# A change to a kernel

A Trainium2 kernel in raw Bass. Each change is traced through the code before it is run; then its result is given, and at the end why.

## The inputs

From the reference program:

~~~python
kernel_name = 'mk_gnn_resnorm_d2_gnn_r8_156d92'
~~~

The reference program's inputs, by name, type and shape:

~~~text
x: float32 [6250, 128]
src: int32 [106250]
dst: int32 [106250]
L0_gnn_W_in: float32 [128, 256]
L0_gnn_b_in: float32 [256]
L0_gnn_router_W: float32 [3, 512, 8]
L0_gnn_router_b: float32 [3, 8]
L0_gnn_weak_W: float32 [3, 4, 256, 256]
L0_gnn_weak_b: float32 [3, 4, 256]
L0_gnn_strong_W1: float32 [3, 4, 256, 512]
L0_gnn_strong_b1: float32 [3, 4, 512]
L0_gnn_strong_W2: float32 [3, 4, 512, 256]
L0_gnn_strong_b2: float32 [3, 4, 256]
L0_gnn_conf_W: float32 [3, 256, 1]
L0_gnn_conf_b: float32 [3, 1]
L0_gnn_W_out: float32 [256, 128]
L0_gnn_b_out: float32 [128]
L1_gnn_W1: float32 [128, 128]
L1_gnn_a_src1: float32 [4, 32]
L1_gnn_a_dst1: float32 [4, 32]
L1_gnn_b1: float32 [128]
L1_gnn_W2: float32 [128, 128]
L1_gnn_a_src2: float32 [1, 128]
L1_gnn_a_dst2: float32 [1, 128]
L1_gnn_b2: float32 [128]
~~~

## The kernel

This version passes the check below. Parts that the changes do not touch are left out, as marked.

~~~python
import concourse.bass as bass
from concourse import mybir
from contextlib import ExitStack
F32 = mybir.dt.float32
BF16 = mybir.dt.bfloat16
I32 = mybir.dt.int32
U32 = mybir.dt.uint32
ALU = mybir.AluOpType
ACT = mybir.ActivationFunctionType
AX = mybir.AxisListType
P = 128
N = 6250
E = 106250
# ... lines 14 to 18 left out
IN, H, LAYERS = 128, 256, 3
LOOPS = 3750
NW, NS = 4, 4
NE = NW + NS
HEADS, HID = 4, 32
HC = HID + 1
GW = HEADS * HC + HEADS
SLOTS = 4
RING = 32
UNITS = RING // SLOTS
GSLOTS = 8
GUNITS = RING // GSLOTS
LEAST = 8
RUN = 64
COLS = GROUPS * RUN + RUN
MROW = 4 + RUN
HP = H + 1
SMAX = E + GROUPS * LEAST + 4 * RING
# ... lines 37 to 39 left out
GBATCH = 7
# ... lines 41 to 43 left out
TEAM = 4
TEAMS = GROUPS // TEAM
# ... lines 46 to 48 left out
SOON = (BATCHES - LATE_TEAMS) * TEAM
BLANK = SOON * P
CELL = 40
# ... lines 52 to 63 stand in the diff
PIECES = sum(len(pieces_of(b)) for b in range(GBATCHES))
LOWEST = -1.5e38
DUMMY_SCORE = -1.0e38
EPS_LN = 1e-5
EPS_GAT = 1e-16
def w(eng, sem, value):
    if not (isinstance(value, int) and value <= 0):
        eng.wait_ge(sem, value)
def gnn_kernel(nc, x, src, dst, W_in, b_in, router_W, router_b, weak_W, weak_b, strong_W1, strong_b1,
# ... lines 73 to 75 left out
    with ctx:
        def sb(name, shape, dt=F32):
            return ctx.enter_context(nc.sbuf_tensor(name, shape, dt))
        def sem(name):
            return ctx.enter_context(nc.semaphore(name))
# ... lines 81 to 101 left out
        ring = sb("ring", [P, RING, HP])
        spots = sb("spots", [P, 2 * RING], I32)
        stage = sb("stage", [P, 2, RING], I32)
        slot_at = sb("slot_at", [P, GROUPS + 1], I32)
        unit_at = sb("unit_at", [P, GROUPS + 1], I32)
# ... lines 107 to 127 left out
        iota = sb("iota", [P, P])
        iota_b = sb("iota_b", [P, P], BF16)
        ident = sb("ident", [P, P])
        ones_b = sb("ones_b", [P, P], BF16)
# ... lines 132 to 138 stand in the diff
        z_at = d_at + GROUPS * P // 2
        hist = wbuf[0:GROUPS, z_at:z_at + 3 * P].rearrange("p (a n) -> p a n", n=P)
        row_pre = sb("row_pre", [GROUPS, 1])
# ... lines 142 to 146 left out
        kmax = sb("kmax", [GROUPS, 1])
# ... lines 148 to 154 left out
        room_x = [x_flat[:, i * TEAM * H:(i + 1) * TEAM * H] for i in range(6)]
        own_logit = room_x[0][:, 0:GROUPS * (NE + 1)].rearrange("p (g e) -> p g e", e=NE + 1)
        agg4, scaled_a, scaled_b, scaled_c = (room_x[i].rearrange("p (j n) -> p j n", n=H) for i in (1, 3, 4, 5))
        x_ring = ring[:].rearrange("p a n -> p (a n)")[:, RING * HP - GROUPS * IN:RING * HP].rearrange("p (g n) -> p g n", n=IN)
        state_t = room_x[2].rearrange("p (k n) -> p k n", k=2)
        turn_cols = room_x[0][:, 448:448 + KEPT].bitcast(I32)
# ... lines 161 to 176 stand in the diff
        long_dummy = sb("long_dummy", [P, 1], I32)
        long_meta = sb("long_meta", [P, 2], I32)
        rt_w = sb("rt_w", [P, LAYERS, 4, NE + 1])
# ... lines 180 to 191 left out
        h_flat = h_team_t[:].rearrange("p k n -> p (k n)")
        early_sum = h_flat.rearrange("p (j n) -> p j n", n=H)
        part = sb("part", [P, H])
# ... lines 195 to 200 stand in the diff
        prep_room = weak[1][:].rearrange("p e n -> p (e n)")
        iota_i = prep_room[:, 0:P].bitcast(I32)
        row_i = prep_room[:, P:2 * P].bitcast(I32)
# ... lines 204 to 241 left out
        gates = sb("gates", [P, TEAM, NE])
# ... lines 243 to 255 left out
        ps_weak = [bank("ps_weak_a"), bank("ps_weak_b")]
        ps_gate = bank("ps_gate")
        ps_wide = ctx.enter_context(nc.psum_tensor("ps_wide", [P, 3 * 512], F32))
        ps_moe, ps_tr, ps_sum = (ps_wide[:, i * 512:(i + 1) * 512] for i in range(3))
# ... lines 260 to 262 left out
        wide = ps_wide[:, 512:3 * 512]
        s_const, s_ints, s_par, s_xin, s_dummy, s_wts = (sem(n) for n in (
            "s_const", "s_ints", "s_par", "s_xin", "s_dummy", "s_wts"))
        s_1h, s_hist, s_tot, s_pre, s_off, s_offT, s_rows, s_first, s_next = (sem(n) for n in (
            "s_1h", "s_hist", "s_tot", "s_pre", "s_off", "s_offT", "s_rows", "s_first", "s_next"))
        s_weak_parts, s_in_parts, s_longstage = sem("s_weak_parts"), sem("s_in_parts"), sem("s_longstage")
        s_blank, s_blanked, s_place, places_kept = sem("s_blank"), sem("s_blanked"), sem("s_place"), sem("places_kept")
        row_landed = [sem(f"row_landed{c}") for c in range(-(-GROUPS // DCHUNK))]
        s_bkt, s_bsum, s_bscan, s_below, s_base, s_own, s_rank, s_meta, s_scat, s_perm = (sem(n) for n in (
            "s_bkt", "s_bsum", "s_bscan", "s_below", "s_base", "s_own", "s_rank", "s_meta", "s_scat", "s_perm"))
        s_runs, s_hperm, s_degp, s_degT, s_kmax, s_cumP, s_cum, s_compact, s_slots, s_slotst, s_slotst_rest, s_long, s_longrun, s_longst = (sem(n) for n in (
            "s_runs", "s_hperm", "s_degp", "s_degT", "s_kmax", "s_cumP", "s_cum", "s_compact", "s_slots",
            "s_slotst", "s_slotst_rest", "s_long", "s_longrun", "s_longst"))
        s_xT, s_xTs, s_h0, s_h0s, s_h0st, s_prep, s_prepP = (sem(n) for n in (
            "s_xT", "s_xTs", "s_h0", "s_h0s", "s_h0st", "s_prep", "s_prepP"))
        gathered = [sem(f"gathered{u}") for u in range(UNITS)]
        ggathered = [sem(f"ggathered{u}") for u in range(GUNITS)]
        garrived, gring_free = sem("garrived"), sem("gring_free")
# ... lines 281 to 288 stand in the diff
            "lgT_ready", "lgT_copied", "logits_ready", "logits_copied", "top_ready", "exp_ready", "gates_ready"))
        w1_ready, relu_ready, w2_ready, mo_copied, mo_added = (sem(n) for n in (
            "w1_ready", "relu_ready", "w2_ready", "mo_copied", "mo_added"))
        weak_ready, weak_copied, weak_added, h_done = sem("weak_ready"), sem("weak_copied"), sem("weak_added"), sem("h_done")
        s_parts, s_strong_parts = sem("s_parts"), sem("s_strong_parts")
        hout_ready, houtT_ready, houtT_copied, b_out_ready, z_ready, var_ready, rstd_ready = (sem(n) for n in (
            "hout_ready", "houtT_ready", "houtT_copied", "b_out_ready", "z_ready", "var_ready", "rstd_ready"))
        x1_ready, x1T_ready, x1T_copied, row_ready, row_done = (sem(n) for n in (
            "x1_ready", "x1T_ready", "x1T_copied", "row_ready", "row_done"))
        shift_ready, p_ready, neg_ready, nexp_ready, z_done = (sem(n) for n in (
            "shift_ready", "p_ready", "neg_ready", "nexp_ready", "z_done"))
        s_out, x_kept = sem("s_out"), sem("x_kept")
        x_landed = [sem(f"x_landed{c}") for c in range(4)]
        block = ctx.enter_context(nc.Block())
        n_par = [0]
        def span_of(eng, g, table):
            return (eng.value_load(table[0:1, bass.ds(g, 1)], min_val=0, max_val=SMAX),
                    eng.value_load(table[0:1, bass.ds(g + 1, 1)], min_val=1, max_val=SMAX))
# ... lines 307 to 311 left out
        def _(sp):
# ... lines 313 to 327 left out
            with nc.allow_non_contiguous_dma(reason="a few columns of weights"):
# ... lines 329 to 337 left out
                for k, (a_s, a_d) in enumerate(((a_src1, a_dst1), (a_src2, a_dst2))):
                    for h in range(HEADS):
                        rows = slice(HID * h, HID * h + HID) if k == 0 else slice(0, P)
# ... lines 341 to 344 left out
            for i, t in enumerate(hidden_tab):
                row = BLANK if i else DUMMY
                sp.dma_start(t[row:row + 1, 0:H], dummy_row[:, :]).then_inc(s_dummy, 16)
            sp.dma_start(hidden_tab[0][DUMMY:DUMMY + 1, H:HP], blank_place[:, :].bitcast(F32)).then_inc(s_dummy, 16)
# ... lines 349 to 379 left out
            for r in range(LAYERS + 2):
# ... lines 381 to 387 left out
                def load(m, half, table=table):
                    at = m * RING if table is not place_tab or r >= LAYERS else m * RING - apart * FIRST_CALL
# ... lines 390 to 462 left out
        def _(pool):
# ... lines 464 to 470 left out
            nc.gpsimd.memset(in_parts, 0.0)
            nc.gpsimd.memset(ident[:], 0.0)
            nc.gpsimd.memset(tri[:], 1.0)
# ... lines 474 to 480 stand in the diff
            nc.gpsimd.affine_select(out=ident[:], in_=ident[:], compare_op=ALU.not_equal, fill=1.0,
                                    base=0, pattern=[[-1, P]], channel_multiplier=1)
            nc.gpsimd.affine_select(out=tri[:], in_=tri[:], compare_op=ALU.is_gt, fill=0.0,
# ... lines 484 to 491 stand in the diff
            nc.gpsimd.tensor_copy(tri_b[:], tri[:])
            nc.gpsimd.iota(nodes, pattern=[[P, GROUPS]], base=0, channel_multiplier=1)
            nc.gpsimd.iota(row_i[:], pattern=[[0, P]], base=0, channel_multiplier=1)
# ... lines 495 to 501 left out
            for c in range(len(row_landed)):
                pool.wait_ge(s_first, c + 1)
                for g in range(c * DCHUNK, min(c * DCHUNK + DCHUNK, GROUPS)):
                    pool.indirect_dma_start(out=run_raw[:, g, :], out_offset=None, in_=src.rearrange("(a e) -> a e", a=1),
                                            in_offset=bass.IndirectOffsetOnAxis(ap=meta[:, g, 1:2], axis=1))\
                        .then_inc(gathered[UNITS - 1] if g < SLOTS else s_runs, 16)
            pool.wait_ge(gathered[UNITS - 1], 16 * SLOTS)
            pool.wait_ge(s_runs, 16 * (GROUPS - SLOTS))
# ... lines 510 to 520 left out
            with pool.If(most > RUN):
# ... lines 522 to 524 left out
                with pool.Fori(0, GROUPS) as g:
                    c0, c1 = span_of(pool, g, cum_full)
# ... lines 527 to 529 left out
                    with pool.Fori(c0, c1) as c:
# ... lines 531 to 547 left out
                        with nc.allow_non_contiguous_dma(reason="one column"):
                            pool.dma_start(slot_tab[:, bass.ds(c, 1)], long_raw[:]).then_inc(s_longst, 16)
# ... lines 550 to 560 left out
            for r in range(LAYERS + 2):
# ... lines 562 to 589 left out
                rows = hidden_rows if r < LAYERS else attention_rows
# ... lines 591 to 624 left out
        def _(dve):
# ... lines 626 to 815 left out
            def compact(g):
                at = dve.value_load(cum_at[0:1, bass.ds(g, 1)], min_val=0, max_val=COLS - RUN)
# ... lines 818 to 829 left out
            def note_places(r, u):
                if r == 0:
                    nc.vector.tensor_copy(spots[:, bass.ds((u % (2 * UNITS)) * SLOTS, SLOTS)],
                                          ring[:, bass.ds((u % UNITS) * SLOTS, SLOTS), H].bitcast(I32))
            wide_s = wide.rearrange("p (s n) -> p s n", n=H)
            def sum_units(r, first, last, begun, ended):
                def rows(u):
# ... lines 837 to 849 stand in the diff
                    note_places(r, u)
                    nc.vector.tensor_tensor(wide_s, wide_s, rows(u), ALU.add).then_inc(ring_free, 1)
                dve.drain()
                dve.wait_ge(arrived, last + 1)
# ... lines 854 to 856 left out
            def add_slots(o):
                return nc.vector.tensor_reduce(o, wide.rearrange("p (s n) -> p n s", n=H), AX.X, ALU.add)
            def mean_of(g, n, j):
                nc.vector.scalar_tensor_tensor(wide[:, 0:H], h_res[:, bass.ds(g, 1), :].rearrange("p a n -> p (a n)"), self_on[:, bass.ds(g, 1)],
                                               wide[:, 0:H], ALU.mult, ALU.add)
                dve.drain()
                add_slots(part[:])
                dve.drain()
# ... lines 865 to 900 stand in the diff
                dve.drain()
# ... lines 902 to 924 stand in the diff
                    if i < CELL // 8 - 1:
# ... lines 926 to 968 stand in the diff
                dve.drain()
                nc.vector.tensor_tensor(turn_cols, turn_cols, kept_cols[:, 0:KEPT], ALU.subtract)
                dve.drain()
                nc.vector.scalar_tensor_tensor(turn_cols, turn_cols, turn_f, kept_cols[:, 0:KEPT], ALU.mult, ALU.add)
                dve.drain().then_inc(turned, 1)
                return dve.value_load(apart_i[0:1, 0:1], min_val=0, max_val=1)
            def fill_up(r):
                with dve.Fori(units_before(r) + (apart * LEAD if r else 0) + used, all_of * (r + 1) + (apart * (LEAD * r) if r else 0)) as q:
                    dve.wait_ge(arrived, q + 1)
# ... lines 978 to 980 left out
                    dve.sem_inc(ring_free, 1)
            def team_of(q, size):
                return h_res[:, bass.ds(q * TEAM, size), :]
            def add_strong(r, q, s, size):
                n = q + r * BATCHES
                dve.drain()
                dve.wait_ge(mo_copied, n * 2 * NS + (2 * s + 2))
                hq = team_of(q, size)
# ... lines 989 to 1003 stand in the diff
                nc.vector.tensor_tensor(logit[:, 0:size, :], logit[:, 0:size, :], own_logit[:, bass.ds(q * TEAM, size), :], ALU.add)
                dve.drain()
                nc.vector.tensor_scalar(ex_in[:, 0:size, 1], logit[:, 0:size, NE], -1.0, None, ALU.mult)
# ... lines 1007 to 1014 left out
            def weigh_experts(r, q, size):
# ... lines 1016 to 1033 left out
                nc.vector.tensor_tensor(gates[:, 0:size, :], gate_ab[:, 0, 0:size, :], gate_ab[:, 1, 0:size, :], ALU.add).then_inc(gates_ready, 1)
            def of_batch(b):
                return range(b * BATCH, min(b * BATCH + BATCH, GROUPS))
            def residual(b):
# ... lines 1038 to 1040 left out
                else:
                    dve.wait_ge(x_landed[(b - 2) // 3], 16 * (3 * BATCH if b < TEAMS - 1 else 1 + BATCH))
# ... lines 1043 to 1051 left out
            def variances(first, last):
                dve.drain()
                nc.vector.tensor_scalar(ln_r[:, 0, first:last], ln_mv[:, first:last, 1], EPS_LN, None, ALU.add).then_inc(var_ready, 1)
            def normalize(b):
                if b == 0:
                    dve.wait_ge(rstd_ready, 1)
                for g in of_batch(b):
                    nc.vector.tensor_scalar(x_ring[:, g, :], x_ring[:, g, :], ln_mv[:, g, 0:1], ln_r[:, 2, g:g + 1],
                                            ALU.subtract, ALU.mult).then_inc(x1_ready, 1)
# ... lines 1061 to 1095 stand in the diff
                    step(q, TEAM, TEAM)
# ... lines 1097 to 1105 stand in the diff
                if r == LAYERS - 1:
# ... lines 1107 to 1114 stand in the diff
            variances(EARLY, GROUPS)
            for b in range(2, TEAMS - 1):
                normalize(b)
# ... lines 1118 to 1132 left out
            for k in range(2):
                r = LAYERS + k
                def lay_out():
                    dve.wait_ge(row_done, (k + 1) * GROUPS)
                    target = ad[k][:].unsqueeze(2).to_broadcast([P, GROUPS, GSLOTS, HEADS])
                    plain, last, first = (h_res[:, :, c * GSLOTS * HEADS:(c + 1) * GSLOTS * HEADS].rearrange("p g (s h) -> p g s h", h=HEADS)
# ... lines 1139 to 1168 left out
                def weigh(count, unit, g, frees=True):
# ... lines 1170 to 1173 left out
                    last = nc.vector.tensor_tensor(terms[:, 0:GSLOTS, :, :], rows_of(unit)[:, :, 0:HEADS * HC].rearrange("p s (h c) -> p s h c", c=HC),
# ... lines 1175 to 1179 left out
                base = gall_of * k
# ... lines 1181 to 1214 left out
                def groups(first, last):
                    with dve.Fori(first, last) as g:
                        c0, c1 = span_of(dve, g, gunit_at)
                        turn(c0, g)
                        units(c0, c1, g)
                def finish(b):
# ... lines 1221 to 1232 left out
                    rows = y.rearrange("p (j n) -> p j n", n=P)
# ... lines 1234 to 1259 left out
                for b in range(GBATCHES):
                    nxt = (b + 1) * GBATCH
                    groups(b * GBATCH + 1, nxt)
                    if nxt < GROUPS:
                        c0, c1 = span_of(dve, nxt, gunit_at)
# ... lines 1265 to 1276 left out
        def _(act):
# ... lines 1278 to 1291 left out
            def natural_h(b):
                for half in range(2):
                    g = b * BATCH + 2 * half
                    n = min(2, GROUPS - g)
                    if n > 0:
                        act.wait_ge(s_h0, b * 2 + half + 1)
                        nc.scalar.activation(h_res[:, g:g + n, :].rearrange("p j n -> p (j n)"), ps_w1[half][:, 0:n * H], ACT.Copy).then_inc(s_h0s, 1)
# ... lines 1299 to 1304 left out
            with act.Fori(0, GROUPS // 2) as i:
                at = act.value_load(cum_at[0:1, bass.ds(i * 2 + 1, 1)], min_val=0, max_val=COLS - RUN)
                act.wait_ge(s_compact, i * 2 + 2)
                nc.scalar.activation(slots_sb[:, bass.ds(at, RUN)], run_raw[:, bass.ds(i * 2 + 1, 1), :].rearrange("p a k -> p (a k)"),
                                     ACT.Copy).then_inc(s_compact, 1)
# ... lines 1310 to 1316 left out
            def own_take(r, q):
                n, size = q + r * BATCHES, min(TEAM, GROUPS - q * TEAM)
                act.wait_ge(own_made, n + 1)
                nc.scalar.activation(own_logit[:, q * TEAM:q * TEAM + size, :],
                                     ps_mo[q % 2][:, 0:size * 16].rearrange("p (j e) -> p j e", e=16)[:, :, 0:NE + 1], ACT.Copy).then_inc(own_taken, 1)
            def take_agg_t(r, q, size, k):
                n = q + r * BATCHES
                act.wait_ge(tr_ready, n * 2 + (k + 1))
                nc.scalar.activation(agg_team_t[:, k, 0:size * P], ps_w1[k][:, 0:size * P], ACT.Copy).then_inc(tr_copied, 1)
            def logits_t(r, q, size):
                act.wait_ge(lgT_ready, q + (r * BATCHES + 1))
                nc.scalar.activation(logit_t[:, 0:size * P], ps_weak[0][0:NE + 1, 0:size * P], ACT.Identity, bias=rt_bias[:, r:r + 1]).then_inc(lgT_copied, 1)
            def logits(r, q, size):
                n = q + r * BATCHES
                act.wait_ge(logits_ready, n + 1)
# ... lines 1332 to 1337 left out
            def relu(r, q, size, s):
                n = q + r * BATCHES
                w(act, w2_ready, n * 2 * NS + 2 * (s - 1))
                for c in range(4):
                    k = (r * NS + s) * 4 + c
                    act.wait_ge(w1_ready, n * 16 + (s * 4 + c + 1))
                    nc.scalar.activation(strong[s % 2][:, c, 0:size * P], ps_w1[c % 2][:, 0:size * P], ACT.Relu, bias=b1_t[:, k:k + 1]).then_inc(relu_ready, 1)
# ... lines 1345 to 1353 left out
            def weak_relu(r, q, size, j):
                n = q + r * BATCHES
                act.wait_ge(gates_ready, n + 1)
                w(act, weak_added, n * TEAM + (j - 1 if j != 1 else 0))
# ... lines 1358 to 1364 stand in the diff
                act.wait_ge(h_done, q + (r * BATCHES + 1))
                nc.scalar.activation(scaled_d[:, 0:size, :], h_res[:, bass.ds(q * TEAM, size), :], ACT.Copy).then_inc(hout_ready, 1)
            def keep_state(r, q, size, late=False):
                act.wait_ge(h_done, q + (r * BATCHES + 1))
                act.dma_start(rows_of_team(hidden_tab[r + 1], q, size), h_res[:, bass.ds(q * TEAM, size), :])\
                    .then_inc(table_late if late else table_early, 16)
            def take_state_t(q, size):
                for k in range(2):
                    act.wait_ge(houtT_ready, q * 2 + (k + 1))
                    nc.scalar.activation(state_t[:, k, 0:size * P], ps_w1[k][:, 0:size * P], ACT.Copy).then_inc(houtT_copied, 1)
            def take_z(q, size):
                act.wait_ge(b_out_ready, q + 1)
# ... lines 1377 to 1383 stand in the diff
                        take_agg_t(r, q, size, k)
                    soon = after < TEAM and r < LAYERS - 1
                    if soon:
                        keep_state(r, q - 1, TEAM, late=after == 0)
# ... lines 1388 to 1393 stand in the diff
                    scale_strong(r, q, size, 0)
                    if tail and r == LAYERS - 1:
                        take_state(r, q - 1, TEAM)
                    elif tail and not soon:
                        keep_state(r, q - 1, TEAM)
                    relu(r, q, size, 2)
                    if size > 1:
                        weak_relu(r, q, size, 1)
                    scale_strong(r, q, size, 1)
                    if tail and r == LAYERS - 1:
                        take_state_t(q - 1, TEAM)
                    relu(r, q, size, 3)
                    if size > 1:
                        weak_relu(r, q, size, 2)
                    scale_strong(r, q, size, 2)
                    if tail and r == LAYERS - 1:
                        take_z(q - 1, TEAM)
                    if size > 1:
                        weak_relu(r, q, size, 3)
# ... lines 1413 to 1420 left out
                step(0, TEAM, TEAM, False)
                with act.Fori(1, TEAMS - 1 if r else TURN_AT) as q:
                    step(q, TEAM, TEAM)
                if r == 0:
# ... lines 1425 to 1431 stand in the diff
                step(TEAMS - 1, TEAM, 1)
                step(TEAMS, 1, 0)
                scale_strong(r, TEAMS, 1, NS - 1)
                if r < LAYERS - 1:
                    keep_state(r, TEAMS, 1, late=True)
            def all_rstd(count, first, last):
# ... lines 1438 to 1440 left out
                nc.scalar.activation(ln_r[:, 2, first:last], ln_r[:, 1, first:last], ACT.Exp, scale=-0.5).then_inc(rstd_ready, 1)
            def batch_operand(b):
                n = min(BATCH, GROUPS - b * BATCH)
                act.wait_ge(x1T_ready, b * BATCH + n)
                nc.scalar.activation(h_team_t[:, b % 2, 0:n * P], ps_team[b % 2][:, 0:n * P], ACT.Copy).then_inc(x1T_copied, n)
# ... lines 1446 to 1472 left out
            def weights(k, b):
# ... lines 1474 to 1478 left out
                first = seen + turns_until(b * GBATCH) if b else seen
# ... lines 1480 to 1485 left out
            def table_operands(b):
                act.wait_ge(x1T_ready, GROUPS + (b + 1) * GBATCH)
                nc.scalar.activation(y_t[:, 0:4 * P], ps_w1[0][:], ACT.Copy)
                nc.scalar.activation(y_t[:, 4 * P:GBATCH * P], ps_w1[1][:, 0:(GBATCH - 4) * P], ACT.Copy).then_inc(x1T_copied, GBATCH)
# ... lines 1490 to 1517 left out
        def _(pe):
            mm = nc.tensor.matmul
# ... lines 1520 to 1620 left out
            def turn_logits(r, q, size):
# ... lines 1622 to 1624 left out
                last.then_inc(logits_ready, 1)
# ... lines 1626 to 1654 left out
            def turn_state(q, done, size, relus):
                pe.wait_ge(hout_ready, done + 1)
# ... lines 1657 to 1661 left out
            def project(done, size):
                pe.wait_ge(houtT_copied, done * 2 + 2)
                for j in range(size):
                    o = ps_w1[0][:, j * IN:(j + 1) * IN]
                    mm(o, ones_row[:], b_out_r[:], start=True, stop=False)
                    for k in range(2):
                        last = mm(o, state_t[:, k, j * P:(j + 1) * P], w_out[:, k, :], start=False, stop=k == 1)
# ... lines 1669 to 1681 stand in the diff
                        if s == NS - 1 and projects:
                            pe.wait_ge(houtT_copied, q * 2)
                        strong_first(r, q, size, s)
                        second(r, q, size, s - 1)
                        if s == 2 and projects:
                            turn_state(q, q - 1, TEAM, 12)
                        if s == NS - 1 and projects:
                            pe.wait_ge(relu_ready, q * 16 + (r * BATCHES * 16 + 16))
                            project(q - 1, TEAM)
                        if s < size:
                            weak_experts(r, q, size, s)
                    if projects:
                        pe.wait_ge(z_ready, q)
# ... lines 1695 to 1701 left out
                        own_turn(r, q + 1)
                    own_logits(r, q)
                pe.wait_ge(own_copied, 2 * BATCHES * (r + 1))
# ... lines 1705 to 1720 stand in the diff
                second(r, TEAMS, 1, NS - 1)
            turn_state(TEAMS, TEAMS, 1, 16)
            project(TEAMS, 1)
# ... lines 1724 to 1733 left out
            def batch_rows(b):
# ... lines 1735 to 1738 left out
                for j in range(n):
                    o = (ps_w1, ps_weak)[b % 2][j // 2][:, j % 2 * (P + 2 * HEADS):(j % 2 + 1) * (P + 2 * HEADS)]
                    mm(o, h_team_t[:, b % 2, j * P:(j + 1) * P], gat_w[0][:], start=True, stop=True).then_inc(row_ready, 1)
# ... lines 1742 to 1785 left out
~~~

## The check

Each version is built for the chip and then run in the instruction-level simulator with its race detector on. The run must end, and the outputs must be finite and agree with the reference within bounds. A version can fail by a data race, a semaphore race, a deadlock, NaN or inf, wrong values, a read of memory that it has not written, or a refusal by the build. The simulator fills memory that was never written with NaN and refuses most reads of bytes that still belong to an earlier tile. The race detector takes semaphore waits and drains, with what follows from them, as order. Queue order serves between TensorE's matmuls and transposes, except in the row-tile case below; on another engine it does not order a compute instruction's write after an earlier compute instruction's read, whatever the distance. It also counts as data races, when nothing orders them, two engines on one PSUM bank and 32-partition quadrant, reads included; two matmuls from different row tiles of one tiling mode into one bank and quadrant; and two Pool instructions in which different Q7 cores both read or both write the same 16 partitions, the cores being counted from each operand's start partition. A wait on an engine's compute instruction covers its earlier compute instructions. Most reads of SBUF or PSUM bytes last written under another tensor's name are refused, padding included.

## Change 1, to the kernel above

~~~diff
--- before.py
+++ after.py
@@ -52,12 +52,14 @@
 KEPT = 224
 FIRST_CALL = 2 * RING
 LEAD = FIRST_CALL // SLOTS
+EARLY_W = (24, 16, 12, 12)
+EARLY_FROM = tuple(sum(EARLY_W[:j]) for j in range(5))
 SROWS = 64
 SCOLS = ET // SROWS
 DCHUNK = 13
 EARLY_X = 6
 EARLY = (TEAMS - 1) * TEAM
-TURN_AT = 6
+TURN_AT, TURN_DONE = 6, 9
 def pieces_of(b):
     groups = range(b * GBATCH, (b + 1) * GBATCH)
     return [(q, [g for g in groups if g // TEAM == q]) for q in sorted({g // TEAM for g in groups})]
@@ -132,7 +134,6 @@
         ones_row = sb("ones_row", [1, P])
         dummy_score = sb("dummy_score", [1, HEADS])
         blank_place = sb("blank_place", [1, 1], I32)
-        above = sb("above", [TEAM, 13])
         apart_i = sb("apart_i", [1, 1], I32)
         bias_all = sb("bias_all", [P, 2, LAYERS * NW * H // P])
         bias_parts_all = sb("bias_parts_all", [P, 3, 2, LAYERS * NW * H // P], BF16)
@@ -161,16 +162,13 @@
         kept_cols = room_x[0][:, 448 + KEPT:448 + 2 * KEPT + FIRST_CALL].bitcast(I32)
         cells, sorted_f, cell_on = (room_x[2][:, i * TEAM * CELL:(i + 1) * TEAM * CELL].rearrange("p (j n) -> p j n", n=CELL) for i in range(3))
         sorted_i = room_x[2][:, 480:680].bitcast(I32)
-        wide4, late4 = room_x[2][:, 680:684], room_x[2][:, 684:688]
-        most_late, spare_w, late_w, early_w, over = (room_x[2][0:TEAM, 688 + i:689 + i] for i in range(5))
-        part_at, part_cut, part_unit = (room_x[2][:, 696 + 9 * i:705 + 9 * i].bitcast(I32) for i in range(3))
-        part_cut_f = room_x[2][:, 723:732]
-        part_before = room_x[2][:, 732:768].rearrange("p (a s) -> p a s", s=SLOTS)
-        near = room_x[2][0:1, 768:773].bitcast(I32)
-        early_len, late_from = (room_x[2][0:1, 776 + 4 * i:780 + 4 * i].bitcast(I32) for i in range(2))
-        turn_ok, turn_f = room_x[2][:, 784:788], room_x[2][:, 788:789]
-        plain_at, parts_gap = (room_x[2][:, 792 + 9 * i:801 + 9 * i] for i in range(2))
-        window_at = room_x[2][0:1, 812:821].bitcast(I32)
+        wide4, late4, early_f = (room_x[2][:, 680 + 5 * i:685 + 5 * i] for i in range(3))
+        lack4, turn_f, most_w = room_x[2][:, 696:700], room_x[2][:, 700:701], room_x[2][:, 701:702]
+        part_at, part_cut, part_unit = (room_x[2][:, 704 + 5 * i:709 + 5 * i].bitcast(I32) for i in range(3))
+        part_cut_f = room_x[2][:, 720:725]
+        part_before = room_x[2][:, 728:748].rearrange("p (a s) -> p a s", s=SLOTS)
+        near, late_to = (room_x[2][0:1, 748 + 5 * i:753 + 5 * i].bitcast(I32) for i in range(2))
+        lacks, lack_n = room_x[2][:, 760:761].bitcast(BF16)[:, 0:1], room_x[2][:, 761:762]
         long_off = sb("long_off", [P, 2])
         long_idx = sb("long_idx", [P, 1], I32)
         long_raw = sb("long_raw", [P, 1], I32)
@@ -195,6 +193,7 @@
         agg_flat = agg_team_t[:].rearrange("p k n -> p (k n)")
         strong = [sb(f"strong{i}", [P, 4, TEAM * P]) for i in range(2)]
         weak = [sb(f"weak{i}", [P, NW, H]) for i in range(2)]
+        weak_terms = [t[:].rearrange("p e n -> p (e n)").rearrange("p (n e) -> p n e", e=NW) for t in weak]
         scaled_d = sb("scaled_d", [P, TEAM, H])
         scaled = [scaled_a, scaled_b, scaled_c, scaled_d]
         from_cur = sb("from_cur", [P, SLOTS])
@@ -281,8 +280,8 @@
         staged = [sem(f"staged{h}") for h in range(2)]
         half_begun, arrived, ring_free, table_done, table_early, table_late = (sem(n) for n in (
             "half_begun", "arrived", "ring_free", "table_done", "table_early", "table_late"))
-        s_rowno, turn_loaded, late_counted, late_turned, late_known, parts_placed, turned, turn_kept = (sem(n) for n in (
-            "s_rowno", "turn_loaded", "late_counted", "late_turned", "late_known", "parts_placed", "turned", "turn_kept"))
+        s_rowno, turn_loaded, late_counted, lack_known, turned, turn_kept = (sem(n) for n in (
+            "s_rowno", "turn_loaded", "late_counted", "lack_known", "turned", "turn_kept"))
         agg_ready, tr_ready, tr_copied = sem("agg_ready"), sem("tr_ready"), sem("tr_copied")
         own_turned, own_copied, own_made, own_taken = sem("own_turned"), sem("own_copied"), sem("own_made"), sem("own_taken")
         lgT_ready, lgT_copied, logits_ready, logits_copied, top_ready, exp_ready, gates_ready = (sem(n) for n in (
@@ -474,7 +473,6 @@
             nc.gpsimd.memset(ones_b[:], 1.0)
             nc.gpsimd.memset(up_one, 0.0)
             nc.gpsimd.memset(wrap, 0.0)
-            nc.gpsimd.memset(above[:], 1.0)
             nc.gpsimd.memset(ones_row[:], 1.0)
             pool.drain().then_inc(s_prep, 1)
             nc.gpsimd.tensor_copy(iota[:], iota_i[:])
@@ -484,8 +482,6 @@
                                     base=0, pattern=[[1, P]], channel_multiplier=-1)
             nc.gpsimd.affine_select(out=up_one, in_=up_one, compare_op=ALU.not_equal, fill=1.0,
                                     base=-1, pattern=[[-1, P]], channel_multiplier=1)
-            nc.gpsimd.affine_select(out=above[:], in_=above[:], compare_op=ALU.is_gt, fill=0.0,
-                                    base=-TEAM, pattern=[[1, 13]], channel_multiplier=-1)
             nc.gpsimd.memset(wrap[0:1, P - 1:P], 1.0)
             pool.drain()
             nc.gpsimd.tensor_copy(iota_b[:], iota[:])
@@ -837,13 +833,11 @@
                     return ring[:, bass.ds((u % UNITS) * SLOTS, SLOTS), 0:H]
                 def slot(u, b):
                     return ring[:, bass.ds((u % UNITS) * SLOTS + b, 1), 0:H].rearrange("p s n -> p (s n)")
-                nc.vector.tensor_scalar(from_cur[:], begun, -1.0, 1.0, ALU.mult, ALU.add)
                 dve.drain()
                 dve.wait_ge(arrived, first + 1)
                 note_places(r, first)
-                for b in range(SLOTS):
-                    taken = nc.vector.tensor_scalar(wide_s[:, b, :], slot(first, b), from_cur[:, b:b + 1], None, ALU.mult)
-                taken.then_inc(ring_free, 1)
+                nc.vector.scalar_tensor_tensor(wide_s, begun.unsqueeze(2).to_broadcast([P, SLOTS, H]), 0.5, rows(first), ALU.is_lt, ALU.mult)\
+                    .then_inc(ring_free, 1)
                 with dve.Fori(first + 1, last) as u:
                     dve.drain()
                     dve.wait_ge(arrived, u + 1)
@@ -865,36 +859,48 @@
                 if j == 0:
                     w(dve, tr_ready, n * 2)
                 return nc.vector.tensor_scalar(agg4[:, j, :], part[:], rdeg[:, bass.ds(g, 1)], None, ALU.mult)
-            def aggregate(r, q, j):
+            def aggregate(r, q, j, c0=None):
                 g, n = q * TEAM + j, q + r * BATCHES
-                c0, c1 = span_of(dve, g, unit_at)
+                if c0 is None:
+                    c0 = dve.value_load(unit_at[0:1, bass.ds(g, 1)], min_val=0, max_val=SMAX)
+                c1 = dve.value_load(unit_at[0:1, bass.ds(g + 1, 1)], min_val=1, max_val=SMAX)
                 base = units_before(r) + (apart * LEAD if r else 0)
                 sum_units(r, base + c0, base + c1, before_cut[:, bass.ds(g, 1), :].rearrange("p a s -> p (a s)"),
                           lambda b: before_cut[:, bass.ds(g + 1, 1), b:b + 1].rearrange("p a s -> p (a s)"))
-                return mean_of(g, n, j)
+                return mean_of(g, n, j), c1
             def units_before(r):
                 return all_of * r + apart * (LEAD * (r - 1)) if r else 0
             def part_units(r, i):
                 c0 = dve.value_load(part_unit[0:1, i:i + 1], min_val=0, max_val=SMAX)
                 c1 = dve.value_load(part_unit[0:1, i + 1:i + 2], min_val=1, max_val=SMAX)
                 sum_units(r, units_before(r) + c0, units_before(r) + c1, part_before[:, i, :], lambda b: part_before[:, i + 1, b:b + 1])
-            def early_part(r, j):
+            def early_units(r, first, last):
+                for u in range(first, last):
+                    j = max(i for i in range(TEAM) if EARLY_FROM[i] <= u * SLOTS)
+                    rows = ring[:, u % UNITS * SLOTS:(u % UNITS + 1) * SLOTS, 0:H]
+                    dve.wait_ge(arrived, units_before(r) + u + 1)
+                    if EARLY_FROM[j] == u * SLOTS:
+                        nc.vector.tensor_copy(wide_s, rows).then_inc(ring_free, 1)
+                    else:
+                        nc.vector.tensor_tensor(wide_s, wide_s, rows, ALU.add).then_inc(ring_free, 1)
+                    dve.drain()
+                    if EARLY_FROM[j + 1] == (u + 1) * SLOTS:
+                        add_slots(early_sum[:, j, :])
+                        dve.drain()
+            def late_part(r, j):
                 part_units(r, j)
-                add_slots(early_sum[:, j, :])
-                dve.drain()
-            def late_part(r, j):
-                part_units(r, TEAM + j)
                 nc.vector.tensor_tensor(wide[:, H:2 * H], wide[:, H:2 * H], early_sum[:, j, :], ALU.add)
                 return mean_of(j, r * BATCHES, j)
             def count_late():
                 nc.vector.memset(kept_cols[:, 0:FIRST_CALL], BLANK)
+                for j in range(TEAM):
+                    nc.vector.memset(early_f[:, j:j + 1], float(EARLY_W[j]))
                 dve.wait_ge(turn_loaded, 32)
-                nc.vector.tensor_tensor(wide4, slot_at[:, 1:TEAM + 1], slot_at[:, 0:TEAM], ALU.subtract)
+                nc.vector.tensor_tensor(wide4[:, 0:TEAM], slot_at[:, 1:TEAM + 1], slot_at[:, 0:TEAM], ALU.subtract)
                 nc.vector.tensor_scalar(near, slot_at[0:1, 0:TEAM + 1], float(TEAM * CELL), None, ALU.min)
-                nc.vector.tensor_scalar(spare_w, kmax[0:TEAM, :], float(-LEAST), None, ALU.add)
                 dve.drain()
                 nc.vector.tensor_tensor(cell_on, iota[:, 0:CELL].unsqueeze(1).to_broadcast([P, TEAM, CELL]),
-                                        wide4.unsqueeze(2).to_broadcast([P, TEAM, CELL]), ALU.is_lt)
+                                        wide4[:, 0:TEAM].unsqueeze(2).to_broadcast([P, TEAM, CELL]), ALU.is_lt)
                 for j in range(TEAM):
                     at = dve.value_load(near[0:1, j:j + 1], min_val=0, max_val=TEAM * CELL)
                     nc.vector.tensor_scalar(cells[:, j, :], kept_cols[:, bass.ds(at + FIRST_CALL, CELL)], -1.0, float(NP + 2), ALU.mult, ALU.add)
@@ -902,23 +908,25 @@
                 nc.vector.tensor_tensor(cells, cells, cell_on, ALU.mult)
                 dve.drain()
                 nc.vector.tensor_scalar(sorted_f, cells, float(NP + 1 - BLANK), None, ALU.is_le)
-                dve.drain()
-                nc.vector.tensor_reduce(late4, sorted_f, AX.X, ALU.add)
-                dve.drain()
-                nc.vector.scalar_tensor_tensor(late4, late4, float(-CELL), wide4, ALU.add, ALU.add)
+                nc.vector.tensor_reduce(most_w, wide4[:, 0:TEAM], AX.X, ALU.max)
+                dve.drain()
+                nc.vector.tensor_reduce(late4[:, 0:TEAM], sorted_f, AX.X, ALU.add)
+                dve.drain()
+                nc.vector.scalar_tensor_tensor(late4[:, 0:TEAM], late4[:, 0:TEAM], float(-CELL), wide4[:, 0:TEAM], ALU.add, ALU.add)
+                dve.drain()
+                nc.vector.tensor_scalar(late4[:, 0:TEAM], late4[:, 0:TEAM], float(LEAST), None, ALU.max)
+                dve.drain()
+                nc.vector.tensor_tensor(late4[:, 0:TEAM], late4[:, 0:TEAM], early_f[:, 0:TEAM], ALU.add)
+                dve.drain()
+                nc.vector.tensor_tensor(lack4, late4[:, 0:TEAM], wide4[:, 0:TEAM], ALU.is_gt)
+                dve.drain()
+                nc.vector.tensor_reduce(turn_f, lack4, AX.X, ALU.max)
+                nc.vector.tensor_scalar(most_w, most_w, float(CELL), None, ALU.is_gt)
+                dve.drain()
+                nc.vector.tensor_tensor(lacks, turn_f, most_w, ALU.max)
                 dve.drain().then_inc(late_counted, 1)
-                dve.wait_ge(late_turned, 1)
-                nc.vector.tensor_reduce(most_late, ps_sum[0:TEAM, 0:P], AX.X, ALU.max)
-                dve.drain()
-                nc.vector.tensor_scalar(most_late, most_late, float(LEAST), None, ALU.max)
-                dve.drain()
-                nc.vector.tensor_tensor(over, most_late, spare_w, ALU.is_gt)
-                nc.vector.tensor_tensor(late_w, most_late, spare_w, ALU.min)
-                dve.drain()
-                nc.vector.tensor_tensor(early_w, kmax[0:TEAM, :], late_w, ALU.subtract)
-                dve.drain().then_inc(late_known, 1)
-            def sort_cells():
-                for i in range(CELL // 8):
+            def sort_cells(first, last):
+                for i in range(first, last):
                     for j in range(TEAM):
                         nc.vector.max(sorted_f[:, j, 8 * i:8 * i + 8], cells[:, j, :])
                     dve.drain()
@@ -926,43 +934,34 @@
                         for j in range(TEAM):
                             nc.vector.match_replace(cells[:, j, :], sorted_f[:, j, 8 * i:8 * i + 8], cells[:, j, :], -1.0)
                         dve.drain()
+            def place_parts():
                 nc.vector.tensor_scalar(sorted_i[:, 0:TEAM * CELL], sorted_f.rearrange("p j n -> p (j n)"), -1.0, float(NP + 2), ALU.mult, ALU.add)
                 nc.vector.memset(sorted_i[:, TEAM * CELL:], 0)
-            def place_parts():
-                nc.vector.tensor_scalar(plain_at[:, 0:TEAM], iota[:, 0:TEAM], float(FIRST_CALL // TEAM), None, ALU.mult)
-                nc.vector.tensor_scalar(plain_at[:, TEAM:2 * TEAM + 1], slot_at[:, 0:TEAM + 1], float(FIRST_CALL), None, ALU.add)
-                nc.vector.tensor_reduce(turn_f, wide4, AX.X, ALU.max)
-                dve.wait_ge(parts_placed, 1)
-                dve.drain()
-                nc.vector.tensor_scalar(window_at, ps_tr[0:1, 0:9], float(TEAM * CELL), None, ALU.min)
-                nc.vector.tensor_tensor(parts_gap, ps_tr[:, 0:9], plain_at, ALU.subtract)
-                nc.vector.tensor_scalar(turn_ok[:, 0:1], ps_tr[:, 9:10], 0.5, None, ALU.is_lt)
-                nc.vector.tensor_scalar(turn_ok[:, 1:2], ps_tr[:, 4:5], float(FIRST_CALL), None, ALU.is_ge)
-                nc.vector.tensor_scalar(turn_ok[:, 2:3], ps_tr[:, 2:3], float(FIRST_CALL - SLOTS), None, ALU.is_le)
-                nc.vector.tensor_scalar(turn_ok[:, 3:4], turn_f, float(CELL), None, ALU.is_le)
-                dve.drain()
-                nc.vector.tensor_reduce(turn_f, turn_ok, AX.X, ALU.min)
-                nc.vector.tensor_tensor(early_len, window_at[:, 1:TEAM + 1], window_at[:, 0:TEAM], ALU.subtract)
-                dve.drain()
-                nc.vector.scalar_tensor_tensor(part_at, parts_gap, turn_f, plain_at, ALU.mult, ALU.add)
+                dve.wait_ge(lack_known, 1)
+                nc.vector.tensor_scalar(turn_f, lack_n, 0.5, None, ALU.is_lt)
+                for j in range(TEAM + 1):
+                    nc.vector.memset(early_f[:, j:j + 1], float(-EARLY_FROM[j]))
+                    nc.vector.memset(late4[:, j:j + 1], float(FIRST_CALL - EARLY_FROM[j]))
+                dve.drain()
+                nc.vector.tensor_tensor(late_to, near, late4[0:1, :], ALU.add)
+                nc.vector.scalar_tensor_tensor(part_at, early_f, turn_f, slot_at[:, 0:TEAM + 1], ALU.mult, ALU.add)
                 nc.vector.tensor_scalar(apart_i[:], turn_f[0:1, :], -1.0, 1.0, ALU.mult, ALU.add)
-                nc.vector.scalar_tensor_tensor(late_from, iota[0:1, 0:TEAM], float(CELL), early_len, ALU.mult, ALU.add)
+                dve.drain()
+                nc.vector.tensor_scalar(part_at, part_at, float(FIRST_CALL), None, ALU.add)
+                nc.vector.tensor_scalar(late_to, late_to, float(TEAM * CELL), None, ALU.min)
                 dve.drain()
                 nc.vector.tensor_scalar(part_cut, part_at, SLOTS - 1, None, ALU.bitwise_and)
                 nc.vector.tensor_scalar(part_unit, part_at, SLOTS.bit_length() - 1, None, ALU.logical_shift_right)
-                nc.vector.tensor_scalar(late_from, late_from, float(TEAM * CELL), None, ALU.min)
                 dve.drain()
                 nc.vector.tensor_copy(part_cut_f, part_cut)
                 dve.drain()
-                nc.vector.tensor_tensor(part_before, iota[:, 0:SLOTS].unsqueeze(1).to_broadcast([P, 9, SLOTS]),
-                                        part_cut_f.unsqueeze(2).to_broadcast([P, 9, SLOTS]), ALU.is_lt)
-                for i in range(2 * TEAM):
-                    at = dve.value_load(window_at[0:1, i:i + 1], min_val=0, max_val=TEAM * CELL)
-                    if i < TEAM:
-                        nc.vector.tensor_copy(turn_cols[:, bass.ds(at, CELL)], sorted_i[:, i * CELL:(i + 1) * CELL])
-                    else:
-                        late = dve.value_load(late_from[0:1, i - TEAM:i - TEAM + 1], min_val=0, max_val=TEAM * CELL)
-                        nc.vector.tensor_copy(turn_cols[:, bass.ds(at, CELL)], sorted_i[:, bass.ds(late, CELL)])
+                nc.vector.tensor_tensor(part_before, iota[:, 0:SLOTS].unsqueeze(1).to_broadcast([P, TEAM + 1, SLOTS]),
+                                        part_cut_f.unsqueeze(2).to_broadcast([P, TEAM + 1, SLOTS]), ALU.is_lt)
+                for j in range(TEAM):
+                    nc.vector.tensor_copy(turn_cols[:, EARLY_FROM[j]:EARLY_FROM[j + 1]], sorted_i[:, j * CELL:j * CELL + EARLY_W[j]])
+                for j in range(TEAM):
+                    at = dve.value_load(late_to[0:1, j:j + 1], min_val=0, max_val=TEAM * CELL)
+                    nc.vector.tensor_copy(turn_cols[:, bass.ds(at, CELL)], sorted_i[:, j * CELL + EARLY_W[j]:(j + 1) * CELL + EARLY_W[j]])
                     dve.drain()
                 at = dve.value_load(near[0:1, TEAM:TEAM + 1], min_val=0, max_val=TEAM * CELL)
                 nc.vector.tensor_copy(turn_cols[:, bass.ds(at, CELL)], kept_cols[:, bass.ds(at + FIRST_CALL, CELL)])
@@ -989,15 +988,15 @@
                 last = nc.vector.tensor_tensor(hq, hq, scaled[s][:, 0:size, :], ALU.add).then_inc(mo_added, 1)
                 if s == NS - 1:
                     dve.drain().then_inc(h_done, 1)
-            def add_weak(r, q, j, size):
+            def add_weak(r, q, j, size, o=wide[:, 0:H]):
                 n = q + r * BATCHES
                 dve.drain()
                 dve.wait_ge(weak_copied, n * 8 + (2 * j + 2 if size == TEAM else 8))
-                nc.vector.tensor_reduce(wide[:, 0:H], weak[j % 2][:].rearrange("p e n -> p n e"), AX.X, ALU.add)\
+                nc.vector.tensor_reduce(o, weak_terms[j % 2], AX.X, ALU.add)\
                     .then_inc(weak_added, 1 if size == TEAM else TEAM)
                 dve.drain()
                 hg = h_res[:, bass.ds(q * TEAM + j, 1), :].rearrange("p a n -> p (a n)")
-                nc.vector.tensor_tensor(hg, hg, wide[:, 0:H], ALU.add)
+                nc.vector.tensor_tensor(hg, hg, o, ALU.add)
             def rank_experts(r, q, size):
                 n = q + r * BATCHES
                 dve.wait_ge(logits_copied, n + 1)
@@ -1061,35 +1060,44 @@
             dve.wait_ge(s_hperm, 16 * GROUPS)
             for r in range(LAYERS):
                 def step(q, size, after, tail=True, meanwhile=()):
-                    def gather_next(j):
+                    def gather_next(j, c0=None):
                         if j < after:
-                            done = aggregate(r, q + 1, j)
+                            done, c1 = aggregate(r, q + 1, j, c0)
                             if j == after - 1:
                                 done.then_inc(agg_ready, 1)
+                            return c1
                     def between():
                         if r == LAYERS - 1 and spare:
                             residual(spare.pop(0))
                     spare = list(meanwhile)
                     if after == 1:
                         add_strong(r, q - 1, NS - 1, TEAM)
-                    gather_next(0)
+                    at = gather_next(0)
                     if after == 1:
                         fill_up(r)
                     elif tail:
                         add_strong(r, q - 1, NS - 1, TEAM)
                     rank_experts(r, q, size)
                     weigh_experts(r, q, size)
-                    add_weak(r, q, 0, size)
+                    scratch = wide[:, 0:H] if after == TEAM or r == LAYERS - 1 else part[:]
+                    add_weak(r, q, 0, size, scratch)
                     for s in range(1, NS):
-                        gather_next(s)
+                        at = gather_next(s, at)
                         between()
                         add_strong(r, q, s - 1, size)
                         between()
                         if s < size:
                             dve.drain()
-                            add_weak(r, q, s, size)
+                            add_weak(r, q, s, size, scratch)
+                        if after == 1 and r < LAYERS - 1:
+                            dve.drain()
+                            early_units(r + 1, (0, 5, 9)[s - 1], (5, 9, 12)[s - 1])
+                at = None
                 for j in range(TEAM):
-                    done = late_part(r, j) if r else aggregate(r, 0, j)
+                    if r:
+                        done = late_part(r, j)
+                    else:
+                        done, at = aggregate(r, 0, j, at)
                 done.then_inc(agg_ready, 1)
                 step(0, TEAM, TEAM, False)
                 with dve.Fori(1, TEAMS - 1 if r else TURN_AT) as q:
@@ -1097,9 +1105,16 @@
                 if r == 0:
                     dve.drain()
                     count_late()
-                    sort_cells()
+                    step(TURN_AT, TEAM, TEAM)
+                    dve.drain()
+                    sort_cells(0, 3)
+                    step(TURN_AT + 1, TEAM, TEAM)
+                    dve.drain()
+                    sort_cells(3, CELL // 8)
+                    step(TURN_AT + 2, TEAM, TEAM)
+                    dve.drain()
                     apart = place_parts()
-                    with dve.Fori(TURN_AT, TEAMS - 1) as q:
+                    with dve.Fori(TURN_DONE, TEAMS - 1) as q:
                         step(q, TEAM, TEAM)
                 step(TEAMS - 1, TEAM, 1, meanwhile=range(0, 6))
                 step(TEAMS, 1, 0, meanwhile=range(6, TEAMS))
@@ -1107,8 +1122,8 @@
                     variances(0, EARLY)
                 add_strong(r, TEAMS, NS - 1, 1)
                 if r < LAYERS - 1:
-                    for j in range(TEAM):
-                        early_part(r + 1, j)
+                    dve.drain()
+                    early_units(r + 1, 12, LEAD)
             normalize(0)
             normalize(1)
             residual(TEAMS)
@@ -1358,7 +1373,7 @@
                 for e in range(NW):
                     if e % 2 == 0:
                         act.wait_ge(weak_ready, n * 8 + (2 * j + e // 2 + 1 if size == TEAM else TEAM * (e // 2 + 1)))
-                    last = nc.scalar.activation(weak[j % 2][:, e, :], ps_weak[e // 2][:, (e % 2) * H:(e % 2 + 1) * H], ACT.Relu, scale=gates[:, j, e:e + 1])
+                    last = nc.scalar.activation(weak_terms[j % 2][:, :, e], ps_weak[e // 2][:, (e % 2) * H:(e % 2 + 1) * H], ACT.Relu, scale=gates[:, j, e:e + 1])
                     if e % 2:
                         last.then_inc(weak_copied, 1 if size == TEAM else TEAM)
             def take_state(r, q, size):
@@ -1377,7 +1392,7 @@
                 nc.scalar.activation(h_res[:, bass.ds((q + 1) * TEAM - TEAM, size), 0:IN], ps_w1[0][:, 0:size * IN].rearrange("p (j n) -> p j n", n=IN),
                                      ACT.Copy).then_inc(z_ready, 1)
             for r in range(LAYERS):
-                def step(q, size, after, tail=True):
+                def step(q, size, after, tail=True, asks=False):
                     if tail:
                         scale_strong(r, q - 1, TEAM, NS - 1)
                     for k in range(2):
@@ -1388,6 +1403,8 @@
                     logits_t(r, q, size)
                     relu(r, q, size, 0)
                     logits(r, q, size)
+                    if asks:
+                        nc.scalar.activation(lack_n, ps_weak[1][:, 511:512], ACT.Copy).then_inc(lack_known, 1)
                     relu(r, q, size, 1)
                     gate_exp(r, q, size)
                     weak_relu(r, q, size, 0)
@@ -1425,7 +1442,10 @@
                     act.wait_ge(places_kept, 16 + 16 * (KEPT // RING))
                     act.dma_start(turn_cols, place_tab[:, 0:KEPT]).then_inc(turn_loaded, 16)
                     act.dma_start(kept_cols[:, FIRST_CALL:], place_tab[:, 0:KEPT]).then_inc(turn_loaded, 16)
-                    with act.Fori(TURN_AT, TEAMS - 1) as q:
+                    with act.Fori(TURN_AT, TURN_DONE - 1) as q:
+                        step(q, TEAM, TEAM)
+                    step(TURN_DONE - 1, TEAM, TEAM, asks=True)
+                    with act.Fori(TURN_DONE, TEAMS - 1) as q:
                         step(q, TEAM, TEAM)
                     act.wait_ge(turned, 1)
                     act.dma_start(turn_tab, turn_cols).then_inc(turn_kept, 16)
@@ -1669,13 +1689,16 @@
                 last.then_inc(b_out_ready, 1)
             pe.wait_ge(s_strong_parts, 16 * len(PART_ROWS))
             for r in range(LAYERS):
-                def step(q, size, after, tail=True):
+                def step(q, size, after, tail=True, asks=False):
                     projects = tail and r == LAYERS - 1
                     if tail:
                         second(r, q - 1, TEAM, NS - 1)
                     turn_agg(r, q, size)
                     router(r, q, size)
                     strong_first(r, q, size, 0)
+                    if asks:
+                        pe.wait_ge(late_counted, 1)
+                        mm(ps_weak[1][:, 511:512], ones_b[:], lacks, start=True, stop=True)
                     turn_logits(r, q, size)
                     weak_experts(r, q, size, 0)
                     for s in range(1, NS):
@@ -1705,16 +1728,11 @@
                 pe.wait_ge(own_taken, BATCHES * (r + 1))
                 pe.wait_ge(s_wts, 16 * WT_DMAS * (r + 1))
                 step(0, TEAM, TEAM, False)
-                with pe.Fori(1, TEAMS - 1 if r else TURN_AT) as q:
+                with pe.Fori(1, TEAMS - 1 if r else TURN_DONE - 1) as q:
                     step(q, TEAM, TEAM)
                 if r == 0:
-                    pe.wait_ge(late_counted, 1)
-                    nc.tensor.transpose(ps_sum[0:TEAM, 0:P], late4, ident[:]).then_inc(late_turned, 1)
-                    pe.wait_ge(late_known, 1)
-                    mm(ps_tr[:, 0:9], early_w.to_broadcast([TEAM, P]), above[:, 4:13], start=True, stop=False)
-                    mm(ps_tr[:, 0:9], late_w.to_broadcast([TEAM, P]), above[:, 0:9], start=False, stop=True)
-                    mm(ps_tr[:, 9:10], over.to_broadcast([TEAM, P]), above[:, 12:13], start=True, stop=True).then_inc(parts_placed, 1)
-                    with pe.Fori(TURN_AT, TEAMS - 1) as q:
+                    step(TURN_DONE - 1, TEAM, TEAM, asks=True)
+                    with pe.Fori(TURN_DONE, TEAMS - 1) as q:
                         step(q, TEAM, TEAM)
                 step(TEAMS - 1, TEAM, 1)
                 step(TEAMS, 1, 0)
~~~

### Trace

1. Hunks in order.
 - Constants: `EARLY_W`, `EARLY_FROM` = (0, 24, 40, 52, 64), `TURN_DONE` = 9.
 - `above` goes, with its memset and affine_select.
 - `room_x[2]` columns 680 to 761 are re-cut, with new `lacks` (bf16) and `lack_n`.
 - `weak_terms` is a new view of `weak`, used by the ACT writer and the DVE reducer.
 - Semaphores `late_turned`, `late_known`, `parts_placed` go; `lack_known` comes.
 - `sum_units` masks its first unit in one instruction.
 - `aggregate` hands on a register.
 - `early_units` replaces `early_part`.
 - `count_late`, `sort_cells` and `place_parts` are rewritten and spread over teams 6 to 8.
 - `add_weak` gains a scratch operand.
 - ACT and PE `step` gain `asks`: a matmul into `ps_weak[1][:, 511:512]` and an ACT copy of it.
 - The PE transpose and prefix matmuls go.

2. Layout of `room_x[2]`. `wide4`, `late4`, `early_f` take 680:685, 685:690, 690:695; `lack4` 696:700; `turn_f` 700; `most_w` 701. `part_at`, `part_cut`, `part_unit` take 704:719; `part_cut_f` 720:725; `part_before` 728:748; `near` 748:753; `late_to` 753:758; `lacks` lies in word 760; `lack_n` is 761. `cells`, `sorted_f`, `cell_on` end at 480 and `sorted_i` covers 480:680. Nothing overlaps, and `state_t` over the same room is read only in the projecting layer. The largest slice of `sorted_i` is j=3: 132 to 172, inside 200. Closed.

3. First unit of `sum_units`. The old factor was 1 - begun; the new one is (begun < 0.5), the same for a 0/1 mask. There is one tensor output in PSUM and both inputs are in SBUF. The ring read carries the `ring_free` increment. The following loop starts with a drain. Closed for the printed masks.

4. `weak_terms`. The flat index is n*NW+e on both sides: ACT writes `[:, :, e]`, 256 elements at step 4; DVE reduces the innermost e. All 1024 elements are written before `weak_copied` reaches its value. Closed.

5. `early_units` during step `TEAMS - 1`. Do `wide` sums survive? Calls are (0,5), (5,9), (9,12), then (12,16). Accumulation crosses calls: u=10..12 is part 2, for example. Between calls `add_weak` would overwrite `wide[:, 0:H]`, but `scratch` is `part[:]` when `after != TEAM` in layers before the last. `gather_next(s)` for s ≥ 1 does nothing with `after` = 1, and step `TEAMS` has `after` = 0. The partial sum survives. A drain stands before each call and after each unit.

6. Could these waits hang? The early rows need the states of the early teams. ACT stores team q-1 under `soon` at the start of its step, before any relu, and for `after` = 1 this needs only `h_done` of team q-1, which DVE signals in `add_strong` before `early_units`. The Pool lines are left out, yet the printed chain shows no cycle.

7. Counting and placing. `count_late` waits `turn_loaded` at 32; ACT issues both loads after its loop up to team 5, which DVE has served. Then `late_counted` goes to 1 before DVE's step 6, while PE asks for it in step 8. `late_to[0]` = min(0+64, 160) = 64, beyond the early columns 0:64. In the fallback a later part may start below 64, but each late copy is followed by a drain, and the blend replaces the result. Each late copy ends at or below 200 of 224. Closed.

8. The question to all partitions. `mm(ps_weak[1][:, 511:512], ones_b[:], lacks, start=True, stop=True)` sums 128 bf16 flags in fp32: exact. The operands are bf16 SBUF and the output is fp32 PSUM. `late_counted` orders the read of `lacks` after its writer. Is the bank free of the previous team's reads? ACT's `take_agg_t` of team 8 follows `weak_relu(…, 3)` of team 7 in ACT's program, and PE must have the copied aggregate before the router; a wait on an ACT compute instruction covers the earlier compute ones. That side closes.

9. The read side. In ACT's step 8 the order is `relu(r, q, size, 0)`, `logits(r, q, size)`, then `nc.scalar.activation(lack_n, ps_weak[1][:, 511:512], ACT.Copy).then_inc(lack_known, 1)`, then `relu(r, q, size, 1)`. `logits` waits `logits_ready`, whose increment sits on a matmul issued after the question, so the value has been written. What holds the next PE write into this bank until the copy has read?

10. PE's step 8 goes question, `turn_logits`, `weak_experts(r, q, size, 0)`. That last call produces what `weak_relu` reads: `ps_weak[e // 2][:, (e % 2) * H:(e % 2 + 1) * H]`. For e=3 this is `ps_weak[1][:, 256:512]`, column 511 included. It is the same bank, the same four quadrants and even the same bytes as the copy's source.

11. The body of `weak_experts` is left out, so possible hidden waits are tested by what they could wait on. Waits on `weak_copied` up to n*8 concern team 7. `lgT_copied`, `relu_ready` at n*16+4 and `logits_copied` come from ACT instructions before the copy; a wait on them covers earlier compute instructions, not a later one. The copy itself increments only `lack_known`, a new name whose only wait is DVE's in `place_parts`, after DVE's whole step 8. The next ACT instruction, `relu(…, 1)` chunk 0, waits `w1_ready` at n*16+5, which comes from `strong_first(r, q, size, 1)`, issued by PE after `weak_experts(…, 0)`. A wait there on anything later in ACT would therefore hang. No DVE path helps either: `gates_ready` needs `gate_exp`, behind `relu(…, 1)`.

12. So no order exists between the ACT read and the PE writes of `weak_experts(…, 0)`. With n = 8 a schedule is: `logits_ready` reaches 9, ACT runs the logits copy, PE goes to e=0,1 then e=2,3 while ACT reaches the question's copy. The Trainium skill's PSUM page says a TensorE write and a ScalarE read on one bank and quadrant at once raise `PSUM_COLLISION`, and that hardware does not arbitrate. If PE is early, `lack_n` holds an expert output, which may flip the turn decision. `start=True` on the question adds no harm, since the weak matmuls follow it.

13. `add_weak` through `part`. In the layers, `part` is otherwise written by `mean_of` and read by the tensor_scalar into `agg4`; the drain at the head of `add_weak` separates them. Closed.

14. Weighing. The register reuse, the column layout and the interleaved early sums close on their printed lines. The ACT read of `ps_weak[1][:, 511:512]` against PE's `weak_experts(…, 0)` has no ordering line, and step 11 shows none can be hidden there without a hang. It is met in layer 0, team 8. The forecast is a data race on a PSUM bank.

Verdict before the run: it fails with a data race (chance of passing: 10 in 100).

### Result

The version failed with a data race.

~~~text
PsumBankConflict: PSUM bank conflict (core 0): PE WRITE(ps_weak_b) and the earlier Activation READ(ps_weak_b) both use PSUM bank 3, partitions 0-31, and nothing orders them: the earlier instruction is Activation instruction #548 and engine PE is only synchronized with Activation instructions through #547.
Prior Instruction I-19130 : ACT Activation out=[dt.float32@x_res_set+2809:[[6272, 128], [1, 1]]] in=[dt.float32@ps_weak_b_set+511:[[512, 128], [1, 1]], 0, 1, 0] func=ActivationFunctionType.Copy  update:S[lack_known]++1
Current Instruction I-22888 :  PE Matmult wait:S[weak_copied]>=64 out=[dt.float32@ps_weak_b_set:[[512, 128], [1, 512]]] in=[dt.bfloat16@wk_parts_set+512:[[3072, 128], [1, 512]], dt.bfloat16@even_rows_set:[[128, 128], [1, 128]]] start_tensor_calc=True stop_tensor_calc=False tile_size=(128, 128) tile_position=(0, 0) 
~~~

## Trying a fix

Steps 9 to 12 found it. Activation #548, I-19130, is the question's copy at `ps_weak_b` column 511; I-22888, waiting for `weak_copied` at 64, is team 8's weak matmul. PE is synchronized only through Activation #547. PE must wait for `lack_known` between `turn_logits` and `weak_experts`.

~~~diff
--- before.py
+++ after.py
@@ -1701,4 +1701,6 @@
                         mm(ps_weak[1][:, 511:512], ones_b[:], lacks, start=True, stop=True)
                     turn_logits(r, q, size)
+                    if asks:
+                        pe.wait_ge(lack_known, 1)
                     weak_experts(r, q, size, 0)
                     for s in range(1, NS):
~~~

The copy increments `lack_known`, so the new wait orders its read before every weak matmul of team 8. The copy needs `logits` and `relu(r, q, size, 0)`, whose matmuls PE issues before the wait, so no cycle is seen. Only one increment exists and DVE's wait stays valid. The remaining risk is a second fault behind the first, in the rewritten placing or the early sums. Chance of passing: 85 in 100.

The patched version passed the check.

The run confirms that the wait removes the conflict and no second fault shows; the patched version was not run on a chip. The patch cures the fault: PE cannot write the bank until the copy has completed. In layer 0's step 8 the weak matmuls into `ps_weak[0]` wait as well, although the copy does not touch that bank. The printed result does not show which turn decision was taken.

## Why change 1 failed

The deciding rule, no two engines unordered on one PSUM bank and quadrant, reads included, is in the check's text. Before the change, the ACT readers of `ps_weak[1]` in a step were `logits` and `weak_relu`, and their `logits_copied` and `weak_copied` increments are what PE waits for before it writes the bank again. The question added a reader outside those counts. By the Trainium skill's PSUM page the colliding read mostly gets wrong data, so a chip can meet the fault too.

The trace in hindsight. Steps 9 to 12 decided it and hold. The hang argument in step 11 concerns waits on ACT instructions after the copy; a wait on the copy itself does not hang, as the patched version shows. Step 14 therefore says too much where it claims that no ordering can be hidden there without a hang. Such a wait was excluded because `lack_known` is a new name with one printed wait, in DVE's `place_parts`. Step 6 rested partly on left-out Pool lines; the patched version keeps the early sums unchanged and passes, which settles that doubt for this check's simulated run, not for every input.

To carry over. When a small result borrows a column of a PSUM bank in use, find the next access to that bank and quadrant by another engine, read or write, and check that the waits at or before it, with what follows from them, reach the borrowing read and not merely the instruction in front of it.
